# A change to a kernel

A Trainium2 kernel in raw Bass. Each change is traced through the code before it is run; then its result is given, and at the end why.

## The inputs

From the reference program:

~~~python
kernel_name = 'mk_decoder_preln_d2_seqx_r4_5f9f77'
~~~

The reference program's inputs, by name, type and shape:

~~~text
x: float32 [8, 112, 512]
ctx_2048: float32 [8, 375, 512]
mask_BxS2_ik0: int32 [8, 375]
mask_BxS2_bk0: bool [8, 375]
L0_attn_wq: float32 [512, 512]
L0_attn_bq: float32 [512]
L0_attn_wk: float32 [512, 512]
L0_attn_bk: float32 [512]
L0_attn_wv: float32 [512, 512]
L0_attn_bv: float32 [512]
L0_attn_wo: float32 [512, 512]
L0_attn_bo: float32 [512]
L0_xattn_Wq: float32 [512, 512]
L0_xattn_bq: float32 [512]
L0_xattn_Wk: float32 [512, 512]
L0_xattn_bk: float32 [512]
L0_xattn_Wv: float32 [512, 512]
L0_xattn_bv: float32 [512]
L0_xattn_Wo: float32 [512, 512]
L0_xattn_bo: float32 [512]
L0_xattn_ln_gamma: float32 [512]
L0_xattn_ln_beta: float32 [512]
L0_xattn_residual_scale: float32 []
L0_ffn_ln1_w: float32 [512]
L0_ffn_ln2_w: float32 [512]
L0_ffn_Wq: float32 [512, 4096]
L0_ffn_Wk: float32 [512, 512]
L0_ffn_Wv: float32 [512, 512]
L0_ffn_Wo: float32 [4096, 512]
L0_ffn_Wr: float32 [512, 32]
L0_ffn_expert_bias: float32 [32]
L0_ffn_Wg: float32 [32, 512, 256]
L0_ffn_Wu: float32 [32, 512, 256]
L0_ffn_Wd: float32 [32, 256, 512]
L0_ffn_Wsg: float32 [512, 256]
L0_ffn_Wsu: float32 [512, 256]
L0_ffn_Wsd: float32 [256, 512]
L1_attn_Wq: float32 [512, 512]
L1_attn_Wk: float32 [512, 512]
L1_attn_Wv: float32 [512, 512]
L1_attn_Wo: float32 [512, 512]
L1_attn_learnable_bias: float32 [32, 256]
L1_attn_softmax_offset: float32 [32]
L1_xattn_norm_w: float32 [512]
L1_xattn_wq: float32 [512, 512]
L1_xattn_wk: float32 [512, 512]
L1_xattn_wv: float32 [512, 512]
L1_xattn_wo: float32 [512, 512]
L1_xattn_wg: float32 [512, 512]
L1_ffn_w_gate: float32 [2048, 512]
L1_ffn_w_up: float32 [2048, 512]
L1_ffn_w_down: float32 [512, 2048]
~~~

## The kernel

This version passes the check below. Parts that the changes do not touch are left out, as marked.

~~~python
import math
from collections import namedtuple
from contextlib import ExitStack, contextmanager
import numpy as np
import concourse.bass as bass
from concourse import mybir
F32 = mybir.dt.float32
F32R = mybir.dt.float32r
BF16 = mybir.dt.bfloat16
I32 = mybir.dt.int32
U8 = mybir.dt.uint8
ALU = mybir.AluOpType
ACT = mybir.ActivationFunctionType
AX_X = mybir.AxisListType.X
P = 128
B, S, D = 8, 112, 512
KC = D // P
T = B * S
# ... lines 19 to 27 left out
E_MOE, TOPK, EI = 32, 8, 256
NC = EI // P
NP_ = 3
HP = P // 2
NHALF = B * S * TOPK // HP + E_MOE - 1
NBLK = (NHALF + 1) // 2
NBC = NBLK + NBLK % 2
# ... lines 35 to 41 stand in the diff
NT = T // P
ROWS_AT = SBUF_TOP - 4 * NT * D
GATE_AT = ROWS_AT - 4 * NT * D
PAIR = 4 * 2 * D
TROWS = (T // P + 1) * P
HR = D + E_MOE
EW = 2 * KC * EI + NC * D
# ... lines 49 to 51 left out
PW = EW // NP_
CONSTS = {}
_at = 0
for _name, _w in (("ident", P), ("halves", 2), ("causal", S),
                  ("cos16", S), ("sin16", S), ("cos128", S), ("sin128", S), ("power", NT)):
    CONSTS[_name] = (_at, _w)
    _at += _w
NCONST = _at
# ... lines 60 to 66 stand in the diff
ROWS = {}
_at = 0
for _name, _w in (("a_bv", D), ("a_bo", D), ("x_bv", D), ("x_bo", D), ("gamma", D), ("beta", D),
                  ("ln1_w", D), ("ln2_w", D), ("expert_bias", E_MOE),
                  ("offset", 32), ("res_scale", 1)):
# ... lines 72 to 77 left out
def tile(k):
    return slice(k * P, (k + 1) * P)
def ring_parts(b):
    at, left = b * S % RT, S
# ... lines 82 to 84 left out
        at, left = (at + now) % RT, left - now
# ... lines 86 to 96 left out
class Early:
    def __init__(self, srcs, raws, his, los, reuses=False, arrived=None):
        self.srcs, self.raws, self.his, self.los, self.reuses = srcs, raws, his, los, reuses
        self.arrived = arrived
# ... lines 101 to 106 left out
    def split_high(self, act, loaded, hi_done):
        act.wait_ge(loaded, 16 * len(self.raws))
        for raw, hi in zip(self.raws, self.his):
            act.activation(hi, raw, ACT.Copy).then_inc(hi_done, 1)
    def split_one_low(self, dve, n, hi_done, lo_done):
        dve.wait_ge(hi_done, n + 1)
        dve.tensor_tensor(self.los[n], self.raws[n], self.his[n].bitcast(F32), ALU.subtract).then_inc(lo_done, 1)
    def split_low(self, pool, hi_done, lo_done):
        for n, (raw, hi, lo) in enumerate(zip(self.raws, self.his, self.los)):
            pool.wait_ge(hi_done, n + 1)
            pool.tensor_tensor(lo, raw, hi.bitcast(F32), ALU.subtract).then_inc(lo_done, 1)
class Norm:
    def __init__(self, nc, g, name, src, kind, eps2=0.0, w=None, keep=None, rows=None, ready=0, loads=(),
                 arrived=None, lead_parts=None):
        self.loads, self.arrived = loads, arrived
        self.lead_parts, self.lead = lead_parts, tiles_of(0) if lead_parts else 0
        self.stack = ExitStack()
        sem = self.stack.enter_context(semaphores(nc, name))
# ... lines 125 to 130 left out
        (self.stats_done, self.aggr_done, self.var_done, self.rstd_done, self.h_done, self.ssq_done, self.ms_done,
         self.rrms_done, self.y_done, self.tr_done, self.hi_done, self.lo_done, self.early_in, self.early_hi,
         self.early_lo) = map(sem, ("stats", "aggr", "var", "rstd", "h", "ssq", "ms", "rrms", "y", "tr", "hi", "lo",
# ... lines 134 to 138 left out
    def load_ahead(self, sp):
        for dst, src in self.loads:
            sp.dma_start(dst, src).then_inc(self.arrived, 16)
# ... lines 142 to 162 left out
    def rows(self, dve, b):
        dve.wait_ge(self.rstd_done, b + 1)
        dve.tensor_scalar(self.h[:, b, :], self.src[:, b, :], self.mv[:, b, 0:1], self.rstd[:, b:b + 1],
                          ALU.subtract, ALU.mult).then_inc(self.h_done, 1)
# ... lines 167 to 190 left out
        for dst, src, arrived in self.ahead:
# ... lines 192 to 274 left out
def project(nc, g, norm, name, w_dram, M, out, weights, bias=None, scale=None, rope=None, value=None, also=None,
            early=None, meanwhile=None, parts=None, spill=None, needs=None,
            halve=None, attend=None):
    with ExitStack() as ctx:
        def sb(n, shape, dt=F32):
            return ctx.enter_context(nc.sbuf_tensor(f"{name}_{n}", shape, dt))
        sem = ctx.enter_context(semaphores(nc, name))
# ... lines 282 to 286 left out
        if early:
            early_in, early_hi, early_lo = map(sem, ("early_in", "early_hi", "early_lo"))
# ... lines 289 to 303 left out
        halves_done = sem("halves") if halve else None
# ... lines 305 to 483 left out
        def _(pe):
# ... lines 485 to 508 left out
            if value and not attend:
                pe.wait_ge(v_lo_done, 1)
                rows, count = (P, NT) if heads is None else (S, B)
# ... lines 512 to 523 left out
def self_attention(nc, g, block, sem, v_lo_done, out_done, all_out, halves_done, name, low, x, qT, kT, v, v_parts, heads, scale,
                   bias, wo_dram, tables_dram, v_bias=None, wo_bias=None, sink=None, bias_in=None, halves=None, q_even=None,
                   following=None):
    SG = heads // 16
# ... lines 528 to 532 left out
    at = [low]
    def sb(n, shape, dt=F32):
        made = nc.alloc_sbuf_tensor_at(f"{name}_{n}", shape, dt, offset=at[0])
        at[0] = (at[0] + 4 * math.prod(shape[1:]) + 31) // 32 * 32
        return made
# ... lines 538 to 552 left out
     r_done, oT_done, y_done, add_done, bo_done, sink_set) = map(sem, (
         "wo_in", "q", "s", "sr", "top", "sub", "exp", "t", "pT", "pv", "few", "rT", "r", "oT", "y", "add", "bo",
         "sink_set"))
# ... lines 556 to 578 left out
    def _(pool):
        def subtract(n, j):
# ... lines 581 to 640 left out
    def _(dve):
# ... lines 642 to 702 left out
        for n in range(N):
# ... lines 704 to 706 left out
            ends = n % SG == SG - 1
# ... lines 708 to 816 left out
def cross_attention(nc, g, name, x, qT, ctx_dram, context, w_hi, w_lo, wo_dram, kind, k_bias=None, v_bias=None,
# ... lines 818 to 821 left out
    with ExitStack() as ctx:
        def sb(n, shape, dt=F32):
            return ctx.enter_context(nc.sbuf_tensor(f"{name}_{n}", shape, dt))
        sem = ctx.enter_context(semaphores(nc, name))
# ... lines 826 to 1289 left out
def group_attention(nc, g, name, x2, q, kT, v_parts, weights, wq_dram, wo_dram, rope, causal, refill):
# ... lines 1291 to 1297 left out
    with ExitStack() as ctx:
        def sb(n, shape, dt=F32):
            return ctx.enter_context(nc.sbuf_tensor(f"{name}_{n}", shape, dt))
        sem = ctx.enter_context(semaphores(nc, name))
# ... lines 1302 to 1329 left out
        def unit_of(i):
            return i // UG, i // GQ % NH, i % GQ
# ... lines 1332 to 1390 left out
        def _(pool):
# ... lines 1392 to 1403 left out
            def subtract(n, u):
# ... lines 1405 to 1587 left out
        def _(pe):
# ... lines 1589 to 1628 left out
            def out_rows(grp, k, at_head, to_head):
                o = NT * grp + k
                if o >= 2 and at_head == 0:
                    pe.wait_ge(add_done, o - 1)
# ... lines 1633 to 1671 left out
def moe(nc, g, name, x, x_back, x2, w, wr_dram, bias, consts_dram, w_dram, rows_dram, sums_dram):
    with ExitStack() as ctx:
        def sb(n, shape, dt=F32):
            return ctx.enter_context(nc.sbuf_tensor(f"{name}_{n}", shape, dt))
        sem = ctx.enter_context(semaphores(nc, name))
# ... lines 1677 to 1681 left out
        part = sb("part", [P, NT, E_MOE])
        key = sb("key", [P, NT, E_MOE])
        sb("spare_words", [P, 32])
        after_scores = (nc.sbuf_base + 31) // 32 * 32
        mc = sb("consts", [P, NMCONST])
        wr = sb("wr", [P, KC, E_MOE])
        largest = sb("largest", [P, NT, TOPK])
        assert NMCONST + KC * E_MOE + NT * TOPK >= HR
        assert 4 * (T + 5 * NT * E_MOE + 32) >= 4 * (2 * KC * P + 2 * D)
# ... lines 1691 to 1699 stand in the diff
        total = sb("total", [P, NT])
        r_total = sb("r_total", [P, NT])
        chosen = sb("chosen", [P, NT, E_MOE], BF16)
        before = sb("before", [P, P], BF16)
        steps = sb("steps", [E_MOE, 2 * E_MOE], BF16)
        ones = sb("ones16", [P, P], BF16)
        over = sb("over", [E_MOE, T // HP])
# ... lines 1707 to 1714 left out
        etab = sb("etab", [1, NHC], I32)
# ... lines 1716 to 1718 left out
        ranked = sb("ranked", [E_MOE, E_MOE], BF16)
        id16 = sb("id16", [E_MOE, 2], BF16)
        ended16 = sb("ended16", [E_MOE, 2], BF16)
# ... lines 1722 to 1729 stand in the diff
        assert 4 * TOPK * (P + NBC) >= 2 * EW
        upper = nc.alloc_sbuf_tensor_at(f"{name}_upper", [P, 2, EW], F32, offset=upper_at)
        spare = sb("spare", [P, NBC])
        idx = sb("idx", [P, NBC], I32)
        upper_idx = sb("upper_idx", [HP, NBC], I32)
        rows = [sb(f"slot_rows{i}", [P, HR]) for i in range(NR - 1)]
        rows.append(nc.alloc_sbuf_tensor_at(f"{name}_slot_rows{NR - 1}", [P, HR], F32, offset=after_scores))
        zero = rows[2][:, :]
# ... lines 1738 to 1746 stand in the diff
        ps_end = ps_c[0:E_MOE, 328:330]
        ps_etab = ps_c[0:E_MOE, 332:332 + NHC]
        ps_rank = ps_c[0:E_MOE, 332 + NHC:334 + NHC]
# ... lines 1750 to 1756 stand in the diff
        LOADS = (NT + 1) // 2
        (consts_in, wr_in, shared_in, ring_in, rows_set, tail_set, share_set, sums_set) = map(sem, (
            "consts_in", "wr_in", "shared_in", "ring_in", "rows_set", "tail_set", "share_set", "sums_set"))
        early_in = [sem(f"early_in{h}") for h in range(LOADS)]
        late_in = [sem(f"late_in{h}") for h in range(LOADS)]
        rows_in = [sem(f"rows_in{i}") for i in range(NR)]
        summed = [sem(f"summed{i}") for i in range(4)]
        odd_in, odd_first, odd_done = map(sem, ("odd_in", "odd_first", "odd"))
        (zero_set, c16_done, aggr_done, sq_done, ms_done, rrms_done, y_done, tr_done, hT_done, x_done) = map(sem, (
            "zero", "c16", "aggr", "sq", "ms", "rrms", "y", "tr", "hT", "x"))
        (sc_done, scT_done, sct_done, sig_done, step, pos_done, nb_step, start_done, key_step, etab_done,
         or_done, list_done, idx_done) = map(sem, (
             "sc", "scT", "sct", "sig", "step", "pos", "nb_step", "start", "key_step", "etab", "or",
             "list", "idx"))
# ... lines 1771 to 1776 stand in the diff
        STEP_MASK = 2 * NT + 2
        STEP_SHARE = 2 * NT + 6
# ... lines 1779 to 1792 stand in the diff
            return min(u + 1, FRONT) + max(u - FRONT - NBLK + 1, 0)
        @block.sync
        def _(sp):
# ... lines 1796 to 1801 stand in the diff
                sp.dma_start(sums_dram[i].rearrange("(a p) d -> p a d", p=P),
                             zero[:, 0:D].unsqueeze(1).broadcast_to([P, TROWS // P, D])).then_inc(sums_set, 16)
            for b in range(NT):
                sp.wait_ge(y_done, b + 1)
# ... lines 1806 to 1825 stand in the diff
                if n >= NR:
                    pool.wait_ge(prod_done, FRONT + n - NR + 1)
                    pool.wait_ge(bt_done, n - NR + 1)
                pool.indirect_dma_start(rows[n % NR][:, :], None, rows_dram[:, :],
                                        bass.IndirectOffsetOnAxis(ap=idx[:, n:n + 1], axis=0)
                                        ).then_inc(rows_in[n % NR], 16)
            def scatter(n):
                pool.wait_ge(yb_done, n + 1)
                at = sums_of(n)
                for i, places in ((2 * at, idx[0:HP, n:n + 1]), (2 * at + 1, upper_idx[:, n:n + 1])):
                    if pairs_in(at, n):
                        pool.wait_ge(summed[i], 16 * pairs_in(at, n))
                    pool.indirect_dma_start(sums_dram[i][:, :], bass.IndirectOffsetOnAxis(ap=places, axis=0),
                                            yb[halves[i % 2], n % 2, :], None, compute_op=ALU.add).then_inc(summed[i], 16)
# ... lines 1840 to 1844 left out
            for b in range(NT):
                pool.tensor_tensor(x[:, b, :], x[:, b, :], x2[:, b, :], ALU.add).then_inc(x_done, 1)
            pool.wait_ge(idx_done, 3)
            pool.wait_ge(rows_set, 16 * NT)
            pool.wait_ge(tail_set, 16)
            pool.wait_ge(share_set, 16)
# ... lines 1851 to 1862 stand in the diff
                act.wait_ge(gu_done, u + 1)
                act.activation(silu[:, u % 2, :], ps_gu[u % 2][:, 0:EI], ACT.Silu).then_inc(silu_done, 1)
            def collect_a(u):
                act.wait_ge(at_done, u + 1)
                if u >= 2:
                    act.wait_ge(dn_done, u - 1)
                act.activation(aT[:, u % 2, :, :], ps_a[:, u % 2 * EI:(u % 2 + 1) * EI].rearrange("p (c s) -> p c s", c=NC),
                               ACT.Copy).then_inc(aT_done, 1)
            def collect_rows(n):
                act.wait_ge(bt_done, n + 1)
                if n >= 2:
                    act.wait_ge(gu_done, FRONT + n - 1)
                act.activation(bT[:, n % 2], ps_t[n % 2][:, :].rearrange("p (k s) -> p k s", k=KC),
                               ACT.Copy).then_inc(bT_done, 1)
            for b in range(NT):
                act.wait_ge(tr_done, b + 1)
                act.activation(hT[:, :, tile(b)], ps_n[b % 4][:, :].rearrange("p (k s) -> p k s", k=KC), ACT.Copy).then_inc(hT_done, 1)
            for t in range(NH):
                act.wait_ge(sc_done, t + 1)
                act.activation(scT[:, t * HT:(t + 1) * HT], ps_r[t][0:E_MOE, 0:HT], ACT.Copy).then_inc(scT_done, 1)
# ... lines 1883 to 1885 left out
            def weigh_blocks(b):
                act.wait_ge(ob_done, b + 1)
                act.activation(one_blk[:, b % 4], one_blk[:, b % 4].bitcast(F32), ACT.Copy,
                               scale=mconst("token")[:, b:b + 1]).then_inc(or_done, 1)
# ... lines 1890 to 1901 left out
            def upper_slot(n):
                rank = act.value_load(rtab[0:1, 2 * n + 1:2 * n + 2], min_val=0, max_val=E_MOE - 1)
                slot = act.snap(rank % RING * EW)
                act.wait_ge(ring_in, rank * 16 + 16)
                return slot
            def copy_upper_gate(n, slot):
                if n >= 2:
                    act.wait_ge(gu_done, FRONT + n - 1)
                for i in range(2):
                    act.activation(upper[:, n % 2, i * KC * EI:(i + 1) * KC * EI], ring[:, bass.ds(slot + i * KC * EI, KC * EI)],
                                   ACT.Copy).then_inc(upper_done, 1)
            def copy_upper_down(n, slot):
                if n >= 2:
                    act.wait_ge(dn_done, FRONT + n - 1)
                act.activation(upper[:, n % 2, 2 * KC * EI:EW], ring[:, bass.ds(slot + 2 * KC * EI, NC * D)],
                               ACT.Copy).then_inc(upper_done, 1)
            def load_odd():
                act.wait_ge(x_done, NT)
# ... lines 1920 to 1927 stand in the diff
            collect_a(4)
            copy_upper_down(0, slot)
            slot = upper_slot(1)
# ... lines 1931 to 1933 left out
            copy_upper_down(1, slot)
            for n in range(NBLK):
                if 1 <= n < NBLK - 1:
# ... lines 1937 to 1953 stand in the diff
            def prod_shared(b):
                u = unit_of(b)
                dve.wait_ge(silu_done, u + 1)
                if u >= 2:
                    dve.wait_ge(at_done, u - 1)
                dve.tensor_tensor(prod[:, u % 2, :], ps_gu[u % 2][:, EI:2 * EI], silu[:, u % 2, :],
                                  ALU.mult).then_inc(prod_done, 1)
            def add_shared(b):
# ... lines 1962 to 1969 stand in the diff
                    dve.wait_ge(list_done, b - 3)
                dve.tensor_tensor(one_blk[:, b % 4], mconst("count")[:, 0:NBC].unsqueeze(1).broadcast_to([P, TOPK, NBC]),
                                  blk[:, b, :].unsqueeze(2).broadcast_to([P, TOPK, NBC]), ALU.is_equal).then_inc(ob_done, 1)
                dve.tensor_tensor(one_row[:, b % 4], mconst("count")[:, 0:P].unsqueeze(1).broadcast_to([P, TOPK, P]),
                                  row[:, b, :].unsqueeze(2).broadcast_to([P, TOPK, P]), ALU.is_equal).then_inc(row_done, 1)
            def choose():
                dve.wait_ge(sig_done, 1)
                dve.tensor_tensor(biased[:, :, :], score[:, :, :], bias.unsqueeze(1).broadcast_to([P, NT, E_MOE]),
# ... lines 1978 to 1987 left out
                dve.tensor_tensor(part[:, :, :], chosen[:, :, :], score[:, :, :], ALU.mult).then_inc(step, 1)
                dve.wait_ge(step, STEP_MASK + 1)
                dve.tensor_reduce(total[:, :], part[:, :, :], AX_X, ALU.add).then_inc(step, 1)
# ... lines 1991 to 1995 left out
            def count_blocks():
# ... lines 1997 to 1999 left out
                dve.tensor_scalar(over[:, :], mconst("halves")[0:E_MOE], nb[:, 0:1], None, ALU.is_lt).then_inc(nb_step, 1)
# ... lines 2001 to 2003 left out
                dve.tensor_copy(nb16[:, :], nb[:, :].broadcast_to([E_MOE, P])).then_inc(nb_step, 1)
                dve.tensor_scalar(used[:, :], nb[:, :], 0.5, None, ALU.is_gt).then_inc(tab_step, 1)
                dve.tensor_scalar(used16[:, :], nb[:, :].broadcast_to([E_MOE, 2]), 0.5, None, ALU.is_gt).then_inc(tab_step, 1)
            def places():
                dve.wait_ge(start_done, 1)
                dve.tensor_scalar(first[:, :], ps_start[:, 0:E_MOE], float(HP), 1.0, ALU.mult, ALU.add).then_inc(key_step, 1)
                dve.tensor_copy(ended[:, :], ps_end[:, 0:1]).then_inc(nb_step, 1)
                dve.tensor_copy(ended16[:, :], ps_end[:, 0:2]).then_inc(tab_step, 1)
                dve.tensor_copy(rank[:, :], ps_rank[:, 0:1]).then_inc(tab_step, 1)
# ... lines 2013 to 2016 left out
                dve.tensor_scalar(past[:, :], mconst("count")[0:E_MOE, 0:NHC], ended[:, 0:1], None,
                                  ALU.is_ge).then_inc(nb_step, 1)
                dve.wait_ge(tab_step, 4)
                dve.tensor_scalar(ranked[:, :], mconst("count")[0:E_MOE, 0:E_MOE], rank[:, 0:1], used[:, 0:1],
                                  ALU.is_equal, ALU.mult).then_inc(tab_step, 1)
# ... lines 2022 to 2027 left out
                dve.tensor_scalar(place[:, :, :], place[:, :, :], 1.0, None, ALU.subtract).then_inc(key_step, 1)
                dve.wait_ge(key_step, 4 + NT)
                dve.tensor_scalar(blk[:, :, :], place[:, :, :], 1.0 / P, 0.498, ALU.mult, ALU.subtract).then_inc(key_step, 1)
                dve.wait_ge(key_step, 5 + NT)
                dve.tensor_scalar(blk[:, :, :], blk[:, :, :], 12582912.0, 12582912.0, ALU.add, ALU.subtract
                                  ).then_inc(key_step, 1)
                dve.wait_ge(key_step, 6 + NT)
# ... lines 2035 to 2048 stand in the diff
                dve.wait_ge(list_done, NT)
                dve.tensor_scalar(spare[:, :], ps_l[:, 0:NBC], 0.0, mconst("spare"), ALU.is_equal, ALU.mult
                                  ).then_inc(idx_done, 1)
                dve.wait_ge(idx_done, 1)
                dve.scalar_tensor_tensor(idx[:, :], ps_l[:, 0:NBC], -1.0, spare[:, :], ALU.add, ALU.add
# ... lines 2054 to 2059 stand in the diff
            dve.tensor_tensor(ms[:, :], mv[:, :, 0], mv[:, :, 0], ALU.mult).then_inc(sq_done, 1)
            dve.wait_ge(sq_done, 1)
            dve.scalar_tensor_tensor(ms[:, :], ms[:, :], 1e-5, mv[:, :, 1], ALU.add, ALU.add).then_inc(ms_done, 1)
            dve.memset(ones[:, :], 1.0).then_inc(c16_done, 1)
            dve.wait_ge(rrms_done, 1)
            for b in range(NT):
                dve.scalar_tensor_tensor(y[:, b, :], x2[:, b, :], rrms[:, b:b + 1], w, ALU.mult, ALU.mult
                                         ).then_inc(y_done, 1)
            dve.wait_ge(consts_in, 16)
            dve.tensor_copy(before[:, :], mconst("before")).then_inc(c16_done, 1)
            dve.tensor_copy(steps[:, :], mconst("steps")[0:E_MOE]).then_inc(c16_done, 1)
            dve.tensor_copy(id16[:, :], mconst("id")[0:E_MOE]).then_inc(c16_done, 1)
# ... lines 2072 to 2089 left out
            def prod_block(n):
                u = FRONT + n
                expert = [dve.value_load(etab[0:1, 2 * n + i:2 * n + i + 1], min_val=0, max_val=E_MOE - 1) for i in range(2)]
# ... lines 2093 to 2098 left out
                p.then_inc(prod_done, 1)
            def collect_y(n):
                dve.wait_ge(dn_done, FRONT + n + 1)
                if n >= 2:
                    at = sums_of(n - 2)
                    dve.wait_ge(summed[2 * at], 16 * pairs_in(at, n - 1))
                    dve.wait_ge(summed[2 * at + 1], 16 * pairs_in(at, n - 1))
                dve.tensor_copy(yb[:, n % 2, :], ps_d[(FRONT + n) % 2][:, :]).then_inc(yb_done, 1)
            def collect_block(n):
                u = FRONT + n
                dve.wait_ge(at_done, u + 1)
# ... lines 2110 to 2115 stand in the diff
                if b < FRONT:
                    dve.wait_ge(add_done, b + 1)
                dve.tensor_tensor(x[:, b, :], x[:, b, :], y[:, b, :], ALU.add).then_inc(odd_first, 1)
                dve.wait_ge(odd_first, b + 1)
                dve.tensor_tensor(x[:, b, :], x[:, b, :], x2[:, b, :], ALU.add).then_inc(odd_done, 1)
# ... lines 2121 to 2149 stand in the diff
        def _(pe):
            def gate_up(u, b):
                if u >= 2:
                    pe.wait_ge(prod_done, u - 1)
# ... lines 2154 to 2157 left out
                o.then_inc(gu_done, 1)
            def gate_up_halves(n, slot):
                u = FRONT + n
                pe.wait_ge(prod_done, u - 1)
# ... lines 2162 to 2168 left out
                o.then_inc(gu_done, 1)
            def turn_a(u):
                pe.wait_ge(prod_done, u + 1)
# ... lines 2172 to 2177 left out
            def down_waits(u):
                pe.wait_ge(aT_done, u + 1)
                if u >= 2:
                    pe.wait_ge(add_done, added_by(u - 2))
                if u >= FRONT + 2:
                    pe.wait_ge(yb_done, min(u - FRONT - 1, NBLK))
            def down_halves(n, slot):
# ... lines 2185 to 2187 left out
                for c in range(NC):
                    at = 2 * KC * EI + c * D
                    pe.matmul(ps_d[u % 2][0:HP, :], aT[:, u % 2, c, 0:HP], ring[:, bass.ds(slot + at, D)],
                              start=(c == 0), stop=(c == NC - 1))
                    o = pe.matmul(ps_d[u % 2][HP:P, :], aT[:, u % 2, c, HP:P], upper[:, n % 2, at:at + D],
                                  start=(c == 0), stop=(c == NC - 1))
                o.then_inc(dn_done, 1)
            def shared_up(b):
                gate_up(unit_of(b), b)
            def shared_down(b):
                u = unit_of(b)
                turn_a(u)
                down_waits(u)
# ... lines 2201 to 2208 stand in the diff
                for j in range(TOPK):
                    o = pe.matmul(ps_l[:, 0:NBC], one_row[:, b % 4, j, :], one_blk[:, b % 4, j, :],
                                  start=(b == 0 and j == 0), stop=(b == NT - 1 and j == TOPK - 1))
# ... lines 2212 to 2241 left out
            for b in range(NT):
                o = pe.matmul(ps_cnt, chosen[:, b, :], ones[:, 0:2], start=(b == 0), stop=(b == NT - 1))
# ... lines 2244 to 2249 left out
            pe.wait_ge(tab_step, 2)
            pe.matmul(ps_rank, steps[:, 0:E_MOE], used16[:, :], start=True, stop=True).then_inc(start_done, 1)
            shared_down(1)
            pe.wait_ge(nb_step, 6)
            pe.wait_ge(tab_step, 5)
# ... lines 2255 to 2262 stand in the diff
            lists(1)
            shared_up(4)
            for b in range(2, NT):
# ... lines 2266 to 2268 left out
            def turn_rows(n):
                pe.wait_ge(rows_in[n % NR], 16 * (n // NR + 1))
                if n >= 2:
                    pe.wait_ge(bT_done, n - 1)
# ... lines 2273 to 2279 stand in the diff
            def slot_of(n):
                rank = pe.value_load(rtab[0:1, 2 * n:2 * n + 1], min_val=0, max_val=E_MOE - 1)
                return pe.snap(rank % RING * EW), pe.snap(rank * 16 + 16)
            slot, loaded = slot_of(0)
            for n in range(NBLK):
                pe.wait_ge(ring_in, loaded)
                pe.wait_ge(bT_done, n + 1)
                gate_up_halves(n, slot)
                if n + 1 < NBLK:
# ... lines 2289 to 2291 left out
                if n + 2 < NBLK:
                    turn_rows(n + 2)
                turn_a(FRONT + n)
                slot_before, slot = slot, slot_next
            down_halves(NBLK - 1, slot_before)
            shared_up(FRONT)
            for b in range(FRONT, NT):
# ... lines 2299 to 2304 stand in the diff
    with ExitStack() as ctx:
        def sb(n, shape, dt=F32):
            return ctx.enter_context(nc.sbuf_tensor(f"{name}_{n}", shape, dt))
        sem = ctx.enter_context(semaphores(nc, name))
        raw, w_hi, w_lo = weights
        silu = sb("silu", [P, NC, HT])
        prod = sb("prod", [P, NC, HT])
        a_hi = sb("a_hi", [P, NH, NC, HT], F32R)
        a_lo = sb("a_lo", [P, NH, NC, HT], F32R)
        share = sb("share", [P, 2, T]) if shares_dram is not None else None
        ps_g, ps_u, ps_d = g.bank[0:2], g.bank[2:4], g.bank[4:8]
        (raw_in, hi_done, lo_done, gu_done, silu_done, prod_done, sh_done, ah_done, al_done, d_done, acc_done,
         zero) = map(sem, ("raw_in", "hi", "lo", "gu", "silu", "prod", "sh", "ah", "al", "d", "acc", "zero"))
# ... lines 2318 to 2333 left out
        def _(sp):
            def body(e, slot, first, last):
                if not first:
                    sp.wait_ge(norm.early_lo, NP_)
                    sp.wait_ge(lo_done, NP_ * e)
                    sp.dma_start(raw[:, :], w_dram[bass.ds(e, 1)].squeeze(0)).then_inc(raw_in, 16)
                if share is not None:
                    sp.wait_ge(sh_done, U * e + U)
                    sp.dma_start(share[:, slot, :],
                                 shares_dram[bass.ds(e, 1), :].squeeze(0).partition_broadcast(P)).then_inc(share_in[slot], 16)
# ... lines 2344 to 2346 left out
        def _(pool):
            def split_low(e, slot, i):
                pool.wait_ge(hi_done, NP_ * e + i + 1)
                pool.tensor_tensor(w_lo[:, slot, i * PW:(i + 1) * PW], raw[:, i * PW:(i + 1) * PW],
                                   w_hi[:, slot, i * PW:(i + 1) * PW].bitcast(F32), ALU.subtract).then_inc(lo_done, 1)
            def body(e, slot, first, last):
                for n in range(U):
                    t, c = divmod(n, NC)
                    if share is not None:
                        if n == 0:
                            pool.wait_ge(share_in[slot], 8 * (e - slot) + 16)
                        pool.wait_ge(prod_done, U * e + n + 1 + PR0)
# ... lines 2359 to 2368 left out
        def _(act):
            def split_high(e, slot, i):
                if i == 0:
                    act.wait_ge(raw_in, 16 * e)
                act.activation(w_hi[:, slot, i * PW:(i + 1) * PW], raw[:, i * PW:(i + 1) * PW], ACT.Copy).then_inc(hi_done, 1)
            def body(e, slot, first, last):
                for n in range(U):
                    t, c = divmod(n, NC)
                    act.wait_ge(gu_done, U * e + n + 1)
# ... lines 2378 to 2380 left out
                    else:
                        act.wait_ge(prod_done, U * e + n + 1 + PR0)
                    act.activation(a_hi[:, t, c, :], prod[:, c, :], ACT.Copy).then_inc(ah_done, 1)
# ... lines 2384 to 2391 left out
        def _(dve):
            def add(e, t):
                for f in range(KC):
# ... lines 2395 to 2397 left out
                    dve.tensor_tensor(dst, ps_d[f][:, 0:HT], dst, ALU.add).then_inc(acc_done, 1)
            def unit(e, n):
                t, c = divmod(n, NC)
                dve.wait_ge(silu_done, U * e + n + 1)
                dve.tensor_tensor(prod[:, c, :], ps_u[c][:, 0:HT], silu[:, c, :], ALU.mult).then_inc(prod_done, 1)
                dve.wait_ge(ah_done, U * e + n + 1)
                dve.tensor_tensor(a_lo[:, t, c, :], prod[:, c, :], a_hi[:, t, c, :].bitcast(F32),
                                  ALU.subtract).then_inc(al_done, 1)
# ... lines 2406 to 2487 left out
def transposed(nc, g, name, parts=None):
    with nc.sbuf_tensor(f"{name}_hT_hi", [P, KC, T], F32R) as hi, nc.sbuf_tensor(f"{name}_hT_lo", [P, KC, T], F32R) as lo:
# ... lines 2490 to 2495 left out
def value_parts(nc, name):
    with nc.sbuf_tensor(f"{name}_v_hi", [P, KC, D], F32R) as hi, nc.sbuf_tensor(f"{name}_v_lo", [P, KC, D], F32R) as lo:
# ... lines 2498 to 2504 left out
def program(nc, a, out):
    with ExitStack() as ctx:
        def sb(n, shape, dt=F32):
            return ctx.enter_context(nc.sbuf_tensor(n, shape, dt))
        g = Shared()
        g.bank = [ctx.enter_context(nc.psum_tensor(f"bank{i}", [P, 512], F32)) for i in range(8)]
# ... lines 2511 to 2525 left out
        g.ones = sb("ones", [P, 32])
# ... lines 2527 to 2540 left out
        x2 = to_mixture.enter_context(nc.sbuf_tensor("f_x2", [P, NT, D], F32))
# ... lines 2542 to 2547 left out
        x_raw_in, f_raw_in, y_raw_in, z_raw_in = (nc.alloc_semaphore(n) for n in ("x_raw_in", "f_raw_in", "y_raw_in", "z_raw_in"))
# ... lines 2549 to 2566 left out
        def first_pair(w_dram, weights, reuses=False):
# ... lines 2568 to 2571 left out
        def expert_weights(st, name, raw):
            return (raw,
                    st.enter_context(nc.sbuf_tensor(f"{name}_w_hi", [P, 2, EW], F32R)),
                    st.enter_context(nc.sbuf_tensor(f"{name}_w_lo", [P, 2, EW], F32R)))
# ... lines 2576 to 2597 left out
        with ExitStack() as st:
# ... lines 2599 to 2611 left out
            f_norm = Norm(nc, g, "f_norm", x, "ln_rms", eps2=1e-5, w=g.row("ln1_w"), keep=x2, rows=norm_rows, ready=NT - 1,
                          arrived=f_raw_in, loads=[(f_raw[:, u, :], a["f_wk"][u]) for u in range(2)],
# ... lines 2614 to 2619 left out
        with ExitStack() as st:
# ... lines 2621 to 2625 left out
            st.enter_context(nc.sbuf_tensor("f_raw_place", [P, 2, KC * P], F32))
# ... lines 2627 to 2629 left out
            with transposed(nc, g, "f", f_norm.lead_parts):
# ... lines 2631 to 2635 left out
                with nc.sbuf_tensor("f_q", [P, GQ, T], F32) as q:
# ... lines 2637 to 2642 left out
        with ExitStack() as st:
# ... lines 2644 to 2648 left out
            y_norm = Norm(nc, g, "y_norm", x, "ln_rms", eps2=1e-6, w=norm_w[:, :], keep=norm_rows, rows=norm_rows, ready=NT - 1,
                          arrived=y_raw_in, loads=[(y_raw[:, u, :], a["y_wq"][u]) for u in range(2)])
# ... lines 2651 to 2712 left out
def packed(i):
# ... lines 2714 to 2725 left out
        at = np.arange(P) % half
# ... lines 2727 to 2730 left out
    for heads in (4, 8):
# ... lines 2732 to 2734 left out
        to = np.arange(P)
        spread = np.zeros((P, KC, P), np.float32)
        for chunk in range(KC):
            head = chunk if heads == 4 else 2 * chunk + to % 32 // 16
            spread[to // 32 * 32 + head * each, chunk, to] = 1.0
        o[f"spread{heads}"] = np.concatenate([one_of, spread.reshape(P, -1)], axis=1).astype(np.float32)
    m = np.zeros((P, NMCONST), np.float32)
    def put_m(name, v):
        m[:v.shape[0], MCONSTS[name][0]:MCONSTS[name][0] + v.shape[1]] = v
    at = np.arange(P)
    put_m("count", np.tile(np.arange(MCONSTS["count"][1])[None, :], (P, 1)).astype(np.float32))
    put_m("before", (at[:, None] < at[None, :]).astype(np.float32))
    put_m("steps", np.concatenate([at[:E_MOE, None] < at[None, :E_MOE], at[:E_MOE, None] <= at[None, :E_MOE]],
                                  axis=1).astype(np.float32))
    put_m("halves", np.tile(np.arange(T // HP)[None, :] * HP, (P, 1)).astype(np.float32))
# ... lines 2750 to 2756 stand in the diff
         "expert_bias": "L0_ffn_expert_bias", "offset": "L1_attn_softmax_offset",
         "res_scale": "L0_xattn_residual_scale"}
    order = np.arange(32).reshape(2, 2, 4, 2).transpose(0, 2, 1, 3).reshape(-1)
    o["rows"] = np.concatenate([np.reshape(i[r[n]][order] if n == "offset" else i[r[n]], -1) for n in ROWS])
    o["pvec"] = np.concatenate([i[n].reshape(KC, P).T for n in ("L0_attn_bq", "L0_attn_bk", "L0_xattn_bq", "L0_xattn_bk")],
# ... lines 2762 to 2764 left out
    o["a_wqk"] = chunked(np.concatenate([i["L0_attn_wq"].T, i["L0_attn_wk"].T], axis=1))
    o["a_wv"] = by_partition(i["L0_attn_wv"].T)
    o["a_wo"] = by_partition(i["L0_attn_wo"].T)
# ... lines 2768 to 2805 left out
~~~

## The check

Each version is built for the chip and then run in the instruction-level simulator with its race detector on. The run must end, and the outputs must be finite and agree with the reference within bounds. A version can fail by a data race, a semaphore race, a deadlock, NaN or inf, wrong values, a read of memory that it has not written, or a refusal by the build. The simulator fills memory that was never written with NaN and refuses most reads of bytes that still belong to an earlier tile.

## Change 1, to the kernel above

~~~diff
--- before.py
+++ after.py
@@ -35,7 +35,9 @@
 NHC = 2 * NBC
 RT = 3 * P
 NR = 4
-TAIL = 10
+LAST = 3
+NSC = NBLK - LAST
+TAIL = 7
 RING = 5
 FRONT = 5
 SBUF_TOP = 229344
@@ -60,7 +62,7 @@
 MCONSTS = {}
 _at = 0
 for _name, _w in (("count", max(P, NHC)), ("before", P), ("steps", 2 * E_MOE), ("halves", T // HP), ("token", NT), ("spare", 1),
-                  ("id", 2), ("own", E_MOE)):
+                  ("id", 2)):
     MCONSTS[_name] = (_at, _w)
     _at += _w
 NMCONST = _at
@@ -1691,9 +1693,12 @@
         bT = nc.alloc_sbuf_tensor_at(f"{name}_bT", [P, 2, KC, P], F32, offset=front_at)
         yb = nc.alloc_sbuf_tensor_at(f"{name}_yb", [P, 2, D], F32, offset=front_at + 4 * 2 * KC * P)
         y = sb("y", [P, NT, D])
+        hT_at = (nc.sbuf_base + 31) // 32 * 32
         hT = sb("hT", [P, KC, T])
         shared = sb("shared", [P, EW])
-        ring = sb("ring", [P, (RING + 1) * EW])
+        ring = sb("ring", [P, RING * EW])
+        y_hi = sb("y_hi", [P, LAST, D], F32R)
+        y_lo = sb("y_lo", [P, LAST, D], F32R)
         mv = sb("mv", [P, NT, 2])
         ms = sb("ms", [P, NT])
         rrms = sb("rrms", [P, NT])
@@ -1722,8 +1727,8 @@
         rtab = sb("rtab", [1, NHC], I32)
         order = sb("order", [1, E_MOE], I32)
         ends = sb("ends", [1, E_MOE], I32)
-        to_slot = sb("to_slot", [1, E_MOE])
-        slots_at = sb("slots_at", [1, E_MOE], I32)
+        never = sb("never", [1, E_MOE])
+        ended_row = sb("ended_row", [1, E_MOE])
         upper_at = (nc.sbuf_base + 31) // 32 * 32
         one_row = sb("one_row", [P, 4, TOPK, P], F32R)
         one_blk = sb("one_blk", [P, 4, TOPK, NBC], F32R)
@@ -1738,9 +1743,20 @@
         silu = sb("silu", [P, 2, EI])
         prod = sb("prod", [P, 2, EI])
         aT = sb("aT", [P, 2, NC, P])
+        last_count = sb("last_count", [P, P])
+        last_idx = sb("last_idx", [P, LAST])
+        last_at = sb("last_at", [P, LAST, NT])
+        hot_front = nc.alloc_sbuf_tensor_at(f"{name}_hot_front", [P, KC, T], F32R, offset=hT_at)
+        hot_back = sb("hot_back", [P, LAST, (NT - FRONT) * P], F32R)
+        def hot(l, k):
+            if k < FRONT:
+                return hot_front[:, l, tile(k)]
+            return hot_back[:, l, tile(k - FRONT)]
         ps_n, ps_r = g.bank[0:4], g.bank[4:6]
         ps_gu, ps_a, ps_d, ps_t = g.bank[0:2], g.bank[2], g.bank[3:5], g.bank[5:7]
         ps_c, ps_l = g.bank[5], g.bank[7]
+        def unit_bank(b):
+            return 3 + (NBLK + b) % 2
         ps_pos = ps_c[:, 0:NT * E_MOE].rearrange("p (b e) -> p b e", b=NT)
         ps_cnt = ps_c[0:E_MOE, 256:258]
         ps_start = ps_c[:, 260:260 + 2 * E_MOE]
@@ -1750,7 +1766,7 @@
         ps_rtab = g.bank[6][0:2, 0:NHC]
         ps_order = g.bank[6][0:2, 160:160 + E_MOE]
         ps_ends = g.bank[6][0:2, 192:192 + E_MOE]
-        ps_used = g.bank[6][0:2, 224:224 + E_MOE]
+        last_bank = [g.bank[i] for i in (7, 5, 6, 0, 1, unit_bank(FRONT), unit_bank(FRONT + 1))]
         halves = (slice(0, HP), slice(HP, P))
         def mconst(n):
             return mc[:, MCONSTS[n][0]:MCONSTS[n][0] + MCONSTS[n][1]]
@@ -1771,6 +1787,7 @@
         (gu_done, silu_done, prod_done, at_done, aT_done, dn_done, add_done) = map(sem, (
             "gu", "silu", "prod", "at", "aT", "dn", "add"))
         (bt_done, bT_done, yb_done, upper_done) = map(sem, ("bt", "bT", "yb", "upper"))
+        (count_in, y_hi_done, hot_done, hot_mm) = map(sem, ("count_in", "y_hi", "hot", "hot_mm"))
         (tab_step, rank_mm, tab_mm, tabs_done, ob_done, row_done, first_sum, total_sum) = map(sem, (
             "tab_step", "rank_mm", "tab_mm", "tabs", "ob", "row", "first_sum", "total_sum"))
         block = ctx.enter_context(nc.Block())
@@ -1779,14 +1796,16 @@
         def sums_of(n):
             return n % 2 if n < NBLK - TAIL else 0
         def pairs_in(at, n):
-            return sum(sums_of(m) == at for m in range(n))
-        def load_even(e, i, into, arrived):
-            e.wait_ge(summed[i], 16 * pairs_in(0, NBLK))
+            return sum(sums_of(m) == at for m in range(min(n, NSC)))
+        def load_even(sp):
+            for i in range(2):
+                sp.wait_ge(summed[i], 16 * pairs_in(0, NBLK))
             for h in range(LOADS):
                 to = min(2 * h + 2, NT)
-                e.dma_start(into[:, 2 * h:to, :],
-                            sums_dram[i][2 * h * P:to * P, :].rearrange("(b s) d -> s b d", s=P)
-                            ).then_inc(arrived[h], 16)
+                sp.wait_ge(odd_done, to)
+                for i, into, arrived in ((0, y, early_in[h]), (1, x2, late_in[h])):
+                    sp.dma_start(into[:, 2 * h:to, :],
+                                 sums_dram[i][2 * h * P:to * P, :].rearrange("(b s) d -> s b d", s=P)).then_inc(arrived, 16)
         def unit_of(b):
             return b if b < FRONT else NBLK + b
         def added_by(u):
@@ -1796,6 +1815,7 @@
             sp.dma_start(wr[:, :, :], wr_dram).then_inc(wr_in, 16)
             sp.dma_start(mc[:, :], consts_dram).then_inc(consts_in, 16)
             sp.dma_start(shared[:, :], w_dram[E_MOE]).then_inc(shared_in, 16)
+            sp.dma_start(last_count[:, :], consts_dram[:, MCONSTS["count"][0]:MCONSTS["count"][0] + P]).then_inc(count_in, 16)
             sp.wait_ge(zero_set, 1)
             sp.dma_start(rows_dram[T:TROWS, :], zero).then_inc(tail_set, 16)
             for i in range(4):
@@ -1806,20 +1826,18 @@
                 sp.dma_start(rows_dram[tile(b), 0:D], y[:, b, :]).then_inc(rows_set, 16)
             sp.wait_ge(step, STEP_SHARE)
             sp.dma_start(rows_dram[0:T, D:HR].rearrange("(b s) e -> s b e", b=NT), score[:, :, :]).then_inc(share_set, 16)
-            sp.wait_ge(tabs_done, 4)
+            sp.wait_ge(tabs_done, 3)
             for r in range(E_MOE):
                 if r >= RING:
                     last = sp.value_load(ends[0:1, r - RING:r - RING + 1], min_val=0, max_val=NBLK)
                 expert = sp.value_load(order[0:1, r:r + 1], min_val=0, max_val=E_MOE - 1)
-                at = sp.value_load(slots_at[0:1, r:r + 1], min_val=0, max_val=RING * EW)
                 if r:
                     sp.wait_ge(ring_in, 16 * r)
                 if r >= RING:
                     sp.wait_ge(dn_done, last + FRONT)
-                sp.dma_start(ring[:, bass.ds(at, EW)], w_dram[bass.ds(expert, 1)].squeeze(0)).then_inc(ring_in, 16)
+                sp.dma_start(ring[:, r % RING * EW:(r % RING + 1) * EW], w_dram[bass.ds(expert, 1)].squeeze(0)).then_inc(ring_in, 16)
             sp.wait_ge(ring_in, 16 * E_MOE)
-            sp.wait_ge(odd_done, NT)
-            load_even(sp, 0, y, early_in)
+            load_even(sp)
         @block.gpsimd
         def _(pool):
             def gather(n):
@@ -1851,12 +1869,12 @@
             pool.wait_ge(sums_set, 64)
             for n in range(3):
                 gather(n)
+            pool.wait_ge(idx_done, 5)
             for n in range(NBLK):
                 if n + 3 < NBLK:
                     gather(n + 3)
-                if n:
+                if 1 <= n <= NSC:
                     scatter(n - 1)
-            scatter(NBLK - 1)
         @block.scalar
         def _(act):
             def silu_of(u):
@@ -1920,8 +1938,11 @@
                 for i, into in ((2, y), (3, x2)):
                     act.wait_ge(summed[i], 16 * pairs_in(1, NBLK))
                     act.dma_start(into[:, :, :], sums_dram[i][0:T, :].rearrange("(b s) d -> s b d", b=NT)).then_inc(odd_in, 16)
+            def last_high(n):
+                act.wait_ge(dn_done, FRONT + n + 1)
+                act.activation(y_hi[:, n - NSC, :], ps_d[(FRONT + n) % 2][:, :], ACT.Copy).then_inc(y_hi_done, 1)
             collect_a(3)
-            act.wait_ge(tabs_done, 4)
+            act.wait_ge(tabs_done, 3)
             act.wait_ge(list_done, NT)
             slot = upper_slot(0)
             copy_upper_gate(0, slot)
@@ -1937,17 +1958,18 @@
                     slot = upper_slot(n + 1)
                     copy_upper_gate(n + 1, slot)
                 silu_of(FRONT + n)
+                if n - 1 >= NSC:
+                    last_high(n - 1)
                 if 1 <= n < NBLK - 1:
                     copy_upper_down(n + 1, slot)
                 if n + 2 < NBLK:
                     collect_rows(n + 2)
                 if n == NBLK - TAIL + 2:
                     load_odd()
+            last_high(NBLK - 1)
             silu_of(unit_of(FRONT))
+            silu_of(unit_of(FRONT + 1))
             collect_a(unit_of(FRONT))
-            silu_of(unit_of(FRONT + 1))
-            act.wait_ge(odd_done, NT)
-            load_even(act, 1, x2, late_in)
             collect_a(unit_of(FRONT + 1))
         @block.vector
         def _(dve):
@@ -1962,8 +1984,6 @@
                 u = unit_of(b)
                 dve.wait_ge(dn_done, u + 1)
                 dve.wait_ge(x_done, b + 1)
-                if b >= FRONT:
-                    dve.wait_ge(odd_done, b + 1)
                 dve.tensor_tensor(x[:, b, :], ps_d[u % 2][:, :], x[:, b, :], ALU.add).then_inc(add_done, 1)
             def rows_of(b):
                 if b >= 4:
@@ -2035,14 +2055,13 @@
                 dve.scalar_tensor_tensor(row[:, :, :], blk[:, :, :], -float(P), place[:, :, :], ALU.mult, ALU.add
                                          ).then_inc(key_step, 1)
                 dve.wait_ge(tab_mm, 1)
-                dve.tensor_scalar(to_slot[:, :], ps_used[0:1, :], float(EW), None, ALU.mult).then_inc(tab_step, 1)
+                dve.tensor_scalar(never[:, :], ps_ends[0:1, :], 0.5, 2.0 * NBLK, ALU.is_lt, ALU.mult).then_inc(tab_step, 1)
                 dve.tensor_copy(order[:, :], ps_order[0:1, :]).then_inc(tabs_done, 1)
-                dve.tensor_scalar(ends[:, :], ps_ends[0:1, :], 0.5, 0.25, ALU.mult, ALU.add).then_inc(tabs_done, 1)
                 dve.wait_ge(tab_step, 6)
-                dve.tensor_tensor(to_slot[:, :], to_slot[:, :], mconst("own")[0:1, :], ALU.mult).then_inc(tab_step, 1)
+                dve.tensor_tensor(ended_row[:, :], ps_ends[0:1, :], never[:, :], ALU.add).then_inc(tab_step, 1)
                 dve.tensor_scalar(rtab[:, :], ps_rtab[0:1, :], float(E_MOE - 1), None, ALU.min).then_inc(tabs_done, 1)
                 dve.wait_ge(tab_step, 7)
-                dve.tensor_scalar(slots_at[:, :], to_slot[:, :], float(RING * EW), None, ALU.add).then_inc(tabs_done, 1)
+                dve.tensor_scalar(ends[:, :], ended_row[:, :], 0.5, 0.25, ALU.mult, ALU.add).then_inc(tabs_done, 1)
                 dve.tensor_scalar(etab[:, :], ps_etab[0:1, :], float(E_MOE - 1), None, ALU.min).then_inc(etab_done, 1)
                 dve.wait_ge(key_step, 7 + NT)
             def indices():
@@ -2054,6 +2073,12 @@
                                          ).then_inc(idx_done, 1)
                 dve.scalar_tensor_tensor(upper_idx[:, :], ps_l[HP:P, 0:NBC], -1.0, spare[HP:P, :], ALU.add, ALU.add
                                          ).then_inc(idx_done, 1)
+                dve.scalar_tensor_tensor(last_idx[:, :], ps_l[:, NSC:NBLK], -1.0, spare[:, NSC:NBLK], ALU.add, ALU.add
+                                         ).then_inc(idx_done, 1)
+                dve.wait_ge(idx_done, 4)
+                dve.tensor_tensor(last_at[:, :, :], last_idx[:, :].unsqueeze(2).broadcast_to([P, LAST, NT]),
+                                  mconst("halves")[:, 0:2 * NT:2].unsqueeze(1).broadcast_to([P, LAST, NT]),
+                                  ALU.subtract).then_inc(idx_done, 1)
             for b in range(NT):
                 dve.bn_aggr(mv[:, b, :], g.stats[:, b, :]).then_inc(aggr_done, 1)
             dve.wait_ge(aggr_done, NT)
@@ -2110,6 +2135,13 @@
                 dve.wait_ge(dn_done, u - 1)
                 dve.tensor_copy(aT[:, u % 2], ps_a[:, u % 2 * EI:(u % 2 + 1) * EI].rearrange("p (c s) -> p c s", c=NC)
                                 ).then_inc(aT_done, 1)
+            def last_low(n):
+                dve.wait_ge(y_hi_done, n - NSC + 1)
+                dve.tensor_tensor(y_lo[:, n - NSC, :], ps_d[(FRONT + n) % 2][:, :], y_hi[:, n - NSC, :].bitcast(F32),
+                                  ALU.subtract).then_inc(yb_done, 1)
+            def one_hot(l, k):
+                dve.tensor_scalar(hot(l, k), last_count[:, :], last_at[:, l, k:k + 1], None, ALU.is_equal
+                                  ).then_inc(hot_done, 1)
             def add_odd(b):
                 dve.wait_ge(odd_in, 32)
                 dve.wait_ge(x_done, NT)
@@ -2121,29 +2153,41 @@
             for n in range(NBLK):
                 prod_block(n)
                 if n:
-                    collect_y(n - 1)
+                    (last_low if n - 1 >= NSC else collect_y)(n - 1)
                 collect_block(n)
-                if n >= NBLK - 3:
-                    for b in range(3 * (n - NBLK + 3), min(3 * (n - NBLK + 3) + 3, NT)):
+                if NT <= n < 2 * NT:
+                    if n == NT:
+                        dve.wait_ge(idx_done, 5)
+                        dve.wait_ge(count_in, 16)
+                        dve.wait_ge(gu_done, FRONT)
+                    for l in range(LAST):
+                        one_hot(l, n - NT)
+                if n == NBLK - 2:
+                    for b in range(2):
                         add_odd(b)
-            def add_first(b):
-                dve.wait_ge(add_done, b + 1)
+            def add_even(b):
+                dve.wait_ge(odd_done, b + 1)
                 dve.wait_ge(early_in[b // 2], 16)
                 dve.tensor_tensor(x[:, b, :], x[:, b, :], y[:, b, :], ALU.add).then_inc(first_sum, 1)
-            def add_last(b):
                 dve.wait_ge(late_in[b // 2], 16)
                 dve.wait_ge(first_sum, b + 1)
                 dve.tensor_tensor(x[:, b, :], x[:, b, :], x2[:, b, :], ALU.add).then_inc(total_sum, 1)
+            def add_last(b):
+                dve.wait_ge(hot_mm, b + 1)
                 dve.wait_ge(total_sum, b + 1)
+                dve.tensor_tensor(x[:, b, :], last_bank[b][:, :], x[:, b, :], ALU.add).then_inc(add_done, 1)
+                dve.wait_ge(add_done, FRONT + b + 1)
                 dve.bn_stats(g.stats[:, b, :], x[:, b, :])
-            collect_y(NBLK - 1)
-            prod_shared(5)
-            prod_shared(6)
-            add_shared(5)
-            for b in range(6):
-                add_first(b)
-            add_shared(6)
-            add_first(6)
+            for b in range(2, 4):
+                add_odd(b)
+            last_low(NBLK - 1)
+            for b in range(4, 6):
+                add_odd(b)
+            prod_shared(FRONT)
+            add_odd(6)
+            prod_shared(FRONT + 1)
+            for b in range(NT):
+                add_even(b)
             for b in range(NT):
                 add_last(b)
         @block.tensor
@@ -2201,8 +2245,15 @@
                 for c in range(NC):
                     at = 2 * KC * EI + c * D
                     o = pe.matmul(ps_d[u % 2][:, :], aT[:, u % 2, c, :], shared[:, at:at + D],
-                                  start=(c == 0), stop=(c == NC - 1))
+                                  start=(c == 0), stop=(c == NC - 1 and b < FRONT))
                 o.then_inc(dn_done, 1)
+            def last_blocks(k):
+                for l in range(LAST):
+                    for part in (y_hi, y_lo):
+                        o = pe.matmul(last_bank[k][:, :], hot(l, k), part[:, l, :],
+                                      start=(l == 0 and part is y_hi and k < FRONT),
+                                      stop=(l == LAST - 1 and part is y_lo))
+                o.then_inc(hot_mm, 1)
             def lists(b):
                 pe.wait_ge(or_done, b + 1)
                 pe.wait_ge(row_done, b + 1)
@@ -2255,8 +2306,7 @@
             pe.matmul(ps_etab, ones[0:E_MOE, 0:E_MOE], past[:, :], start=True, stop=True)
             pe.matmul(ps_rtab, used16[:, :], past[:, :], start=True, stop=True)
             pe.matmul(ps_order, id16[:, :], ranked[:, :], start=True, stop=True)
-            pe.matmul(ps_ends, ended16[:, :], ranked[:, :], start=True, stop=True)
-            pe.matmul(ps_used, ones[0:E_MOE, 0:2], ranked[:, :], start=True, stop=True).then_inc(tab_mm, 1)
+            pe.matmul(ps_ends, ended16[:, :], ranked[:, :], start=True, stop=True).then_inc(tab_mm, 1)
             shared_up(3)
             shared_down(2)
             lists(0)
@@ -2273,7 +2323,7 @@
                 for k in range(KC):
                     t = pe.transpose(ps_t[n % 2][:, k * P:(k + 1) * P], rows[n % NR][:, k * P:(k + 1) * P], g.const("ident"))
                 t.then_inc(bt_done, 1)
-            pe.wait_ge(tabs_done, 4)
+            pe.wait_ge(tabs_done, 3)
             pe.wait_ge(etab_done, 1)
             turn_rows(0)
             turn_rows(1)
@@ -2299,6 +2349,12 @@
                 if b + 1 < NT:
                     shared_up(b + 1)
                 shared_down(b)
+            pe.wait_ge(hot_done, LAST * NT)
+            pe.wait_ge(yb_done, NBLK)
+            pe.wait_ge(bT_done, NBLK)
+            pe.wait_ge(prod_done, NBLK + NT)
+            for k in range(NT):
+                last_blocks(k)
 def experts(nc, g, norm, name, w_dram, E, acc, weights, shares_dram=None):
     U = NH * NC
     DT = NH * KC
@@ -2750,7 +2806,6 @@
     put_m("token", at[:, None] + 1.0 + P * np.arange(NT)[None, :])
     put_m("spare", at[:, None] + T + 1.0)
     put_m("id", np.tile(at[:, None], (1, 2)).astype(np.float32))
-    put_m("own", np.tile((np.arange(E_MOE) % RING - RING)[None, :], (P, 1)).astype(np.float32))
     o["m_consts"] = m
     r = {"a_bv": "L0_attn_bv", "a_bo": "L0_attn_bo", "x_bv": "L0_xattn_bv", "x_bo": "L0_xattn_bo",
          "gamma": "L0_xattn_ln_gamma", "beta": "L0_xattn_ln_beta", "ln1_w": "L0_ffn_ln1_w", "ln2_w": "L0_ffn_ln2_w",
~~~

### Trace

1. Hunks, in order.
 - Constants: LAST=3, NSC=NBLK-LAST, TAIL 10→7. `own` leaves MCONSTS.
 - Buffers: `ring` loses a slot; `y_hi`, `y_lo`, `last_count`, `last_idx`, `last_at`, `hot_back` are new; `hot_front` is laid over `hT`; `never`/`ended_row` replace `to_slot`/`slots_at`.
 - PSUM: `unit_bank`, `last_bank`; `ps_used` goes. Semaphores `count_in, y_hi_done, hot_done, hot_mm` are new.
 - SP: `last_count` load, static ring slot, `load_even` for both tensors. Pool: `idx_done` 5, scatters stop at NSC.
 - ACT: `last_high`, reordered tail. DVE: table arithmetic, `last_idx/last_at`, `last_low`, `one_hot`, new tail. PE: `last_blocks`, an open group for the late shared units, `tab_mm` moved.

2. Numbers. T=896, NT=7, NHALF=112+31=143, NBLK=72, NSC=69, EW=3072, HR=544. NMCONST is 144+128+64+14+7+1+2=360. The assert needs 360+128+56=544 >= 544, which holds exactly. In bytes 1440+512+224=2176, each a multiple of 32, so `rows[3]` at `after_scores` still covers just consts, `wr` and `largest`.
 Space: `ring` gives back 12288 bytes, and `y_hi`+`y_lo` take 2*6144=12288. The rest adds about 3.7 KB less 128 bytes. The base and several allocations are left out, so the total cannot be formed.

3. Does `gather(3)` overwrite `mc` before `last_at` reads `mconst("halves")`? `idx_done` runs spare 1, idx 2, upper_idx 3, last_idx 4, last_at 5. Pool gathers 0, 1, 2 into `rows[0..2]`, then `pool.wait_ge(idx_done, 5)` precedes `gather(3)`. Later `one_hot` reads `last_count`, a separate copy loaded under `count_in`, not `mc`. Closed.

4. Table values. `tab_step` reaches 5 with `ranked`, 6 with `never`, 7 with `ended_row`; `tabs_done` counts order, rtab, ends = 3, and SP, ACT and PE all wait 3. The last PSUM read of bank 6 is `ended_row`, before `ends`, so `turn_rows(1)` cannot write it early.
 Can an unused rank overwrite a live ring slot? With U used experts, padded halves use rank U, loaded after rank U-5 has ended. Rank U+5 would replace it, but `ps_ends` for rank U is 0, so `never`=144 and `ends`=72.25→72, and SP waits `dn_done` 77, after the last block. A used rank with ended 2k+1 gives k+0.75→k+1, and `max_val=NBLK` holds. With U=32 rank 31 is real. No slot is lost, and no block needs a load that waits for 77.

5. Scatter accounting. `pairs_in(1,72)` counts odd m<65: 32. `pairs_in(0,72)` counts 33 even m up to 64 plus 65..68: 37. Pool runs `scatter(0)`..`scatter(68)`, matching `min(n, NSC)`. `load_odd` runs at n=67 and needs scatter 63, whose `yb_done` 64 comes at DVE trip 64; ACT is not needed beyond that. `collect_y` runs only for n<=68. DVE meets `add_odd(0)` at n=70, after the load was issued at 67.

6. One-hots. `last_at[p,l,k]` = token - 128k, from `halves` columns 0,2,..,12 = 0,128,..,768. Spare slots hold 896+p, giving 128..255 at k=6, so none matches a count of 0..127. Then `hot.T @ y` puts slot rows on token partitions, and a token in both halves of a block is summed. Orientation and values are right.
 Does `hot_front` destroy `hT` still needed by `shared_up(5)` and `(6)`? k<5 writes only tiles 0..4 of the l planes; k=5,6 go to `hot_back`. Tiles 0..4 are read by shared units 0..4, and `dve.wait_ge(gu_done, FRONT)` follows them. The Trainium skill's TensorE page says matmuls complete in program order, so the router reads issued earlier are covered too.

7. High and low parts. n=69 is u=74, bank 3; n=70 bank 4; n=71 bank 3. ACT `last_high(69)` at n=70 waits `dn_done` 75; DVE `last_low(69)` waits `y_hi_done` 1, so the two engines do not read the bank together. PE may rewrite bank 3 for u=76 only after `yb_done` 70, raised by `last_low(69)`. Shared u=77 waits 71, u=78 waits min(72,72)=72. `added_by(75)` and `added_by(76)` are both 5, which the front units supply, so the later `add_done` is not awaited there.

8. Is there a cycle in the tail? DVE after trip 71: add_odd 2,3; `last_low(71)`, needing ACT after `dn_done` 77, which follows collect_block(71); add_odd 4,5; `prod_shared(5)`. ACT does silu 77, silu 78, then collect_a 77, 78. PE issues shared_up(5), shared_up(6), then shared_down(5). `gate_up(78)` needs `prod_done` 77, already met by block 71, and no `collect_a`. `silu(78)` reuses the slot read by prod 76, covered by that same wait. `prod_shared(6)` needs `at_done` 77, block 71's. No cycle.

9. `last_blocks`: banks 7,5,6,0,1,4,3 are distinct. Bank 7's readers end before `hot_done` 21; banks 5,6 are freed by `bT_done` 72; banks 0,1 by `prod_done` 79 = 5+72+2. `y_hi` and `y_lo` come under `yb_done` 72.
 For k=5,6 `start` is never set: u=77 is odd, so `ps_d[1]` is bank 4, equal to `unit_bank(5)`; u=78 is bank 3. The Trainium skill's PSUM page says a matmul without `first_mm` adds where the bit is set; shared_down set it over all 512 columns and no other group touches those banks between. The add is correct.
 Both operands are F32R, and output is 512 fp32, one bank. `y_hi` and `hot` are written as F32R by ACT and DVE.

10. Final sums. `load_even` waits `odd_done` 2,4,6,7 before overwriting `y` and `x2` tiles, so `add_odd` has read them. Each `early_in[h]`, `late_in[h]` gets one 16. `add_last(b)` waits `hot_mm` b+1 and `total_sum` b+1, then `add_done` 5+b+1, which it has just raised, before `bn_stats`. DVE reads bank b while PE is in a later, different bank. Units 5 and 6 enter x once, through banks 4 and 3.

11. Nothing found breaks order, values or legality. The riskiest new access is `hot_front` over `hT`, closed by `dve.wait_ge(gu_done, FRONT)` and the k<FRONT split. What remains is the unseen space total, with a few KB of growth. The forecast is a pass.

Verdict before the run: it passes the check (chance of passing: 84 in 100).

### Result

The version passed the check. It also gave the right result on a Trainium2 chip.

## Why change 1 passed

A near version failed with a data race:

~~~text
RaceCondition: Single-core race (core 0)
WRITE(m_ring) without proper synchronization with prior op READ(m_ring) which is Activation instruction #1067, but this WRITE is only synchronized with Activation instructions through #1059. The current op is SDMA packets on HWDGE queue of SP (qSPDynamicHW) engines 0,1,2,3,4,5,6,7,8,9,10,11,12,13,14,15 (#164 on engine 0).
Prior Instruction I-16679 : ACT Activation out=[dt.float32@m_upper_11988_set+3072:[[6144, 128], [1, 1024]]] in=[dt.float32@m_ring_set:R[Activation_tmp_16677][[15360, 128], [1, 1024]], 0, 1, 0] func=ActivationFunctionType.Copy  update:S[m_upper]++1
[cut]
~~~

From that version to this one:

~~~diff
--- before.py
+++ after.py
@@ -1728,4 +1728,6 @@
         order = sb("order", [1, E_MOE], I32)
         ends = sb("ends", [1, E_MOE], I32)
+        never = sb("never", [1, E_MOE])
+        ended_row = sb("ended_row", [1, E_MOE])
         upper_at = (nc.sbuf_base + 31) // 32 * 32
         one_row = sb("one_row", [P, 4, TOPK, P], F32R)
@@ -2054,7 +2056,11 @@
                                          ).then_inc(key_step, 1)
                 dve.wait_ge(tab_mm, 1)
+                dve.tensor_scalar(never[:, :], ps_ends[0:1, :], 0.5, 2.0 * NBLK, ALU.is_lt, ALU.mult).then_inc(tab_step, 1)
                 dve.tensor_copy(order[:, :], ps_order[0:1, :]).then_inc(tabs_done, 1)
-                dve.tensor_scalar(ends[:, :], ps_ends[0:1, :], 0.5, 0.25, ALU.mult, ALU.add).then_inc(tabs_done, 1)
+                dve.wait_ge(tab_step, 6)
+                dve.tensor_tensor(ended_row[:, :], ps_ends[0:1, :], never[:, :], ALU.add).then_inc(tab_step, 1)
                 dve.tensor_scalar(rtab[:, :], ps_rtab[0:1, :], float(E_MOE - 1), None, ALU.min).then_inc(tabs_done, 1)
+                dve.wait_ge(tab_step, 7)
+                dve.tensor_scalar(ends[:, :], ended_row[:, :], 0.5, 0.25, ALU.mult, ALU.add).then_inc(tabs_done, 1)
                 dve.tensor_scalar(etab[:, :], ps_etab[0:1, :], float(E_MOE - 1), None, ALU.min).then_inc(etab_done, 1)
                 dve.wait_ge(key_step, 7 + NT)
~~~

The most fragile place is the ring, whose destination is now the static `r % RING` with no spare slot. `rtab` counts used experts already ended, so every half after the last real one asks for rank U, U being the number of used experts (rank 31 if all 32 are used). Its slot stays in use until the last block, half 143 of block 71 always being padding, since NHALF is 143.

Rank U+5 refills that slot and waits on `ends[U]`. In the near version `ps_ends` of an unused rank is 0, so `ends` was 0.25, stored as 0, and `dn_done` 5 had long been met. Nothing held the load behind the padding's copies. The message shows this: an SP write to `m_ring` against an ACT copy from it into `upper` at element 3072, the buffer of odd blocks. The message does not name the rank, but the repair changes `ends` only from entry U on, and so only the loads from rank U+5 on.

`never` adds 144 where the end is below 0.5, giving 72.25, stored as 72; SP then waits for `dn_done` 77, raised after block 71's last `down_halves` matmul. The rule, from the code: a refill must wait for the last reader of its slot, padding included. `tab_step` 6 and 7 order the added DVE operations.

The trace in hindsight. Step 4 decided the ring: padded halves use rank U, and `ends`=72 holds rank U+5 until `dn_done` 77. That is what the near version lacked.

One statement in step 4 is false: "The last PSUM read of bank 6 is `ended_row`". The `rtab` operation, issued after `ended_row`, reads `ps_rtab` in bank 6. The close survives, since `rtab` itself raises `tabs_done`, `ends` waits for `tab_step` 7, and PE waits for 3.

The other counts recompute: 37 and 32 scatters, banks 7,5,6,0,1,4,3, `prod_done` 79, `yb_done` 72. Step 2 left the space total open because allocations are not printed; the passing build settles it. Step 11 ranked `hot_front` as riskiest; the passing run met no race there, and no run shown lacks its wait.

To carry over. When a ring loses the spare slot that took loads for unused entries, find which entry the padding work still reads, and check that the refill of that entry's slot waits past the last padding block.
